# A change to a kernel

A Trainium2 kernel in raw Bass for eight cores. Each change is traced through the code before it is run; then its result is given, and at the end why.

## The inputs

From the reference program:

~~~python
kernel_name = 'mk_sandwich_d1_jaxref_2048_a8a6bc'
def setup_inputs(seed: int = 0):
    np.random.seed(seed)
    _w = jnp.asarray
    def _L0_attn_setup():
        import jax, jax.numpy as jnp
        import numpy as np
        HEADS = 16
        key = jax.random.key(seed)
        ks = jax.random.split(key, 5)
        B, T, D = (2, 2048, 2048)
        s = 0.02
        return {'x': jax.random.normal(ks[0], (B, T, D), dtype=jnp.float32), 'Wq': jax.random.normal(ks[1], (D, D), dtype=jnp.float32) * s, 'Wk': jax.random.normal(ks[2], (D, D), dtype=jnp.float32) * s, 'Wv': jax.random.normal(ks[3], (D, D), dtype=jnp.float32) * s, 'Wo': jax.random.normal(ks[4], (D, D), dtype=jnp.float32) * s}
    _L0_attn_in = _L0_attn_setup()
    def _L0_ffn_setup():
        import jax, jax.numpy as jnp
        import numpy as np
        HIDDEN = 2048
        INTER = 5632
        B, S = (2, 2048)
        def _ternary(key, shape):
            return jax.random.randint(key, shape, -1, 2).astype(jnp.float32)
        key = jax.random.key(seed)
        ks = jax.random.split(key, 7)
        x = jax.random.normal(ks[0], (B, S, HIDDEN), dtype=jnp.float32)
        gate_w = _ternary(ks[1], (INTER, HIDDEN))
        up_w = _ternary(ks[2], (INTER, HIDDEN))
        down_w = _ternary(ks[3], (HIDDEN, INTER))
        gate_s = jax.random.uniform(ks[4], (INTER,), minval=0.01, maxval=0.1, dtype=jnp.float32)
        up_s = jax.random.uniform(ks[5], (INTER,), minval=0.01, maxval=0.1, dtype=jnp.float32)
        down_s = jax.random.uniform(ks[6], (HIDDEN,), minval=0.01, maxval=0.1, dtype=jnp.float32)
        return {'x': x, 'gate_w': gate_w, 'up_w': up_w, 'down_w': down_w, 'gate_s': gate_s, 'up_s': up_s, 'down_s': down_s}
    _L0_ffn_in = _L0_ffn_setup()
    _d = {
        "L0_attn_x": _L0_attn_in["x"],
        "L0_attn_Wq": _L0_attn_in["Wq"],
        "L0_attn_Wk": _L0_attn_in["Wk"],
        "L0_attn_Wv": _L0_attn_in["Wv"],
        "L0_attn_Wo": _L0_attn_in["Wo"],
        "L0_ffn_gate_w": _L0_ffn_in["gate_w"],
        "L0_ffn_up_w": _L0_ffn_in["up_w"],
        "L0_ffn_down_w": _L0_ffn_in["down_w"],
        "L0_ffn_gate_s": _L0_ffn_in["gate_s"],
        "L0_ffn_up_s": _L0_ffn_in["up_s"],
        "L0_ffn_down_s": _L0_ffn_in["down_s"],
    }
    _x0 = _d["L0_attn_x"]
    _d["L0_attn_x"] = jax.random.normal(jax.random.fold_in(jax.random.key(seed), 1), (4, 4096, 2048), dtype=_x0.dtype)
    del _x0
    return _d
~~~

## The kernel

This version passes the check below. Parts that the changes do not touch are left out, as marked.

~~~python
import numpy as np
import concourse.bass as bass
import concourse.mybir as mybir
from concourse.bass_utils import run_bass_kernel_spmd
from contextlib import ExitStack
F32 = mybir.dt.float32
BF16 = mybir.dt.bfloat16
AF = mybir.ActivationFunctionType
ALU = mybir.AluOpType
D = 2048
T = 4096
H = 16
ND = 16
NI = 44
NIG = 11
# ... lines 16 to 19 left out
NA = 18
class Side:
    def __init__(self, k):
        self.k = k
        if k == 0:
# ... lines 25 to 42 stand in the diff
        self.t_own = 128 * self.n_own
        self.chunks = []
        for own, tiles in ((True, self.own), (False, [t for t in self.keys if t not in self.own])):
            for n in range(0, len(tiles), 4):
                self.chunks.append((own, n, tiles[n], len(tiles[n:n + 4])))
        self.col = {t0: (t0 - self.own[0]) for t0, n in self.blocks}
SIDES = (Side(0), Side(1))
NOUT = 128 * max(sd.n_own for sd in SIDES)
ENGS = ("sync", "tensor", "vector", "scalar", "gpsimd")
DMAQ = ("qc",) + tuple(f"qx{i}" for i in range(3)) + ("qw0", "qw1") \
    + ("qcd", "qs0", "qs1", "qs2", "qs3", "qk0", "qk1", "qv0", "qv1", "qwq0", "qwq1", "qcast") \
    + tuple(f"qwo{i}" for i in range(4)) + tuple(f"qr{i}" for i in range(3)) \
    + tuple(f"qy{i}" for i in range(3)) + ("qzs0", "qzs1", "qz0", "qz1") \
    + tuple(f"qg{i}" for i in range(3)) + tuple(f"qd{i}" for i in range(5)) \
    + ("qyl0", "qyl1", "qds", "qdr0", "qdr1") + tuple(f"qo{i}" for i in range(4)) + tuple(f"qf{i}" for i in range(4))
SEMS = ("pe", "dve", "act", "pool") + DMAQ
class Rec:
# ... lines 60 to 65 stand in the diff
            return
        sem, val = ev
        if val <= 0 or self.seen[eng].get(sem, 0) >= val:
            return
        self.seen[eng][sem] = val
        self.items[eng].append(("w", sem, val))
    def op(self, eng, fn, waits=(), inc=None):
        for ev in waits:
            self.wait(eng, ev)
        amt = 0
        if inc is not None:
            amt = 16 if inc in DMAQ else 1
            self.cnt[inc] += amt
        self.items[eng].append(("o", fn, inc, amt))
# ... lines 80 to 85 stand in the diff
    nc = bass.Bass("TRN2", target_bir_lowering=False)
    dts = {}
    for name, shape, dt, kind in [
        ("x", [T, D], F32, "ExternalInput"),
        ("wq", [H, 128, 16 * 128], F32, "ExternalInput"),
        ("wk", [4, 128, 16 * 512], F32, "ExternalInput"),
        ("wv", [4, 128, 16 * 512], F32, "ExternalInput"),
        ("wo", [D, D], F32, "ExternalInput"),
        ("gw", [NIG, 128, 16 * 512], F32, "ExternalInput"),
        ("uw", [NIG, 128, 16 * 512], F32, "ExternalInput"),
        ("dw", [4, 128, NI * 512], F32, "ExternalInput"),
        ("gs2", [128, NI], F32, "ExternalInput"),
        ("us2", [128, NI], F32, "ExternalInput"),
        ("dsb", [128, D], F32, "ExternalInput"),
        ("ident", [128, 128], F32, "ExternalInput"),
        ("ind", [64, NA], F32, "ExternalInput"),
        ("cnt", [128, 40], F32, "ExternalInput"),
        ("side", [1, 1], mybir.dt.int32, "ExternalInput"),
        ("out", [NOUT, D], F32, "ExternalOutput"),
        ("kscr", [H, 128, T], BF16, "Internal"),
        ("vscr", [H, 128, T], BF16, "Internal"),
        ("woc", [D, D], BF16, "Internal"),
        ("gwc", [NIG, 128, 16 * 512], BF16, "Internal"),
        ("uwc", [NIG, 128, 16 * 512], BF16, "Internal"),
        ("dwc", [4, 128, NI * 512], BF16, "Internal"),
        ("yscr", [NOUT // 128, 128, D], F32, "Internal"),
# ... lines 112 to 114 left out
    base = ((nc.sbuf_base + 63) // 64) * 64
    sh = Ctx
    off = base + 204800
    def small(name, shape, dt):
        nonlocal off
        n = shape[1] * (4 if dt == F32 else 2)
# ... lines 121 to 126 stand in the diff
    sh.c64 = small("c64", [64, 128], BF16)
    sh.ind = small("ind_sb", [64, NA], BF16)
    sh.cnt = small("cnt_sb", [128, 40], F32)
    sh.eps = small("eps", [128, 1], F32)
    sh.gs2 = small("gs2_sb", [128, NI], F32)
    sh.us2 = small("us2_sb", [128, NI], F32)
    sh.bna = [small(f"bna{i}", [128, 24], F32) for i in range(2)]
    sh.mva = [small(f"mva{i}", [128, 2], F32) for i in range(2)]
    sh.lva = [small(f"lva{i}", [128, 1], F32) for i in range(2)]
    sh.rsa = [small(f"rsa{i}", [128, 1], F32) for i in range(2)]
    sh.nma = [small(f"nma{i}", [128, 1], F32) for i in range(2)]
    sh.bnb = [small(f"bnb{i}", [128, 24], F32) for i in range(2)]
    sh.mvb = [small(f"mvb{i}", [128, 2], F32) for i in range(2)]
    sh.lvb = [small(f"lvb{i}", [128, 1], F32) for i in range(2)]
    sh.rsb = [small(f"rsb{i}", [128, 1], F32) for i in range(2)]
    sh.bn4 = small("bn4", [128, 96], F32)
    sh.mv4 = small("mv4", [128, 8], F32)
    sh.lv4 = small("lv4", [128, 4], F32)
    sh.rs4 = small("rs4", [128, 4], F32)
# ... lines 146 to 151 stand in the diff
        c = Ctx()
        c.nc, c.d, c.sd, c.r = nc, dts, sd, Rec()
        layout(c, base)
        phase_a(c)
# ... lines 156 to 158 left out
        progs.append(c)
    sems = {}
    with ExitStack() as stack:
        for name in SEMS:
# ... lines 163 to 170 stand in the diff
                            inst = it[1](E)
# ... lines 172 to 182 stand in the diff
            blk.vector(mk("vector"))
            blk.scalar(mk("scalar"))
            blk.gpsimd(mk("gpsimd"))
    return nc
def layout(c, base):
    nc, sd = c.nc, c.sd
    kk = sd.k
    def A(name, shape, dt, offset):
# ... lines 191 to 207 stand in the diff
        o_rz = o_pt + 2048 * sd.npt
        o_zad = o_xs + 16 * K
        o_wq = o_xn
        o_q = o_st
# ... lines 212 to 224 stand in the diff
        c.xlo = A("xlo", [128, D], BF16, offset=o_pt + 12288)
        c.sbig = A("sbig", [128, 32 * 64], BF16, offset=o_pt + 16384)
    c.aall = A("aall", [128, H * sd.t_own], BF16, offset=o_aall)
    c.kh = [A(f"kh{i}", [128, TK], BF16, offset=o_kv[i]) for i in range(2)]
    c.vh = [A(f"vh{i}", [128, TK], BF16, offset=o_kv[i] + 2 * TK) for i in range(2)]
    c.pt = [A(f"pt{i}", [128, 1024], BF16, offset=o_pt + i * 2048) for i in range(sd.npt)]
    c.rz = A("rz", [128, 512], F32, offset=o_rz)
    c.zad = A("zad", [128, 1024], F32, offset=o_zad)
    c.zhi = A("zhi", [128, 512], BF16, offset=o_zad + 4096)
# ... lines 234 to 247 stand in the diff
    c.fall = A("fall", [128, 4 * D], F32, offset=o_oth)
    o_dp = [o_xn, o_xn + 4096, o_st, o_st + 4096, 61440]
    c.dp = [A(f"dp{i}", [128, 4 * 512], BF16, offset=o_dp[i]) for i in range(5)]
    c.dr = [A("dr0", [128, 8 * 2048], BF16, offset=o_w),
            A("dr1", [128, 3 * 2048], BF16, offset=o_oth + 32768)]
    o_yr = [45056, 45056 + 8192, o_oth + 32768 + 12288, o_oth + 32768 + 20480]
    c.yr = [A(f"yr{i}", [128, D], F32, offset=o_yr[i]) for i in range(4)]
    c.yl = [A(f"yl{i}", [128, 1024], F32, offset=o_xs + i * 4096) for i in range(2)]
    c.dsb = A("dsb_sb", [128, D], F32, offset=o_xs + 8192)
    c.sg = [A(f"sg{i}", [128, 512], F32, offset=o_xs + 16384 + i * 2048) for i in range(4)]
def bank(c, i):
    return c.ps[i // 2][:, (i % 2) * 512:(i % 2) * 512 + 512]
def dma(c, eng, sem, out_ap, in_ap, waits=()):
    return c.r.op(eng, lambda E: E.dma_start(out_ap, in_ap), waits=waits, inc=sem)
def mm(c, out, lhsT, rhs, start, stop, waits=(), inc=False):
    return c.r.op("tensor", lambda E: E.matmul(out, lhsT, rhs, start=start, stop=stop),
                  waits=waits, inc="pe" if inc else None)
def tp(c, out, in_, waits=(), inc=False):
    return c.r.op("tensor", lambda E: E.transpose(out, in_, c.idn[:]),
                  waits=waits, inc="pe" if inc else None)
def vop(c, name, *args, waits=(), **kw):
    return c.r.op("vector", lambda E: VEC[name](E, *args, **kw), waits=waits, inc="dve")
def sop(c, name, *args, waits=(), **kw):
    return c.r.op("scalar", lambda E: ACT[name](E, *args, **kw), waits=waits, inc="act")
def pop(c, name, *args, waits=(), **kw):
    return c.r.op("gpsimd", lambda E: VEC[name](E, *args, **kw), waits=waits, inc="pool")
VEC = {
# ... lines 275 to 281 left out
    "causal": lambda E, o, pat, fill: E.affine_select(o, o, pattern=pat, compare_op=ALU.is_ge,
                                                      fill=fill[0], base=0, channel_multiplier=-1),
# ... lines 284 to 292 left out
def cast_list(c):
    d = c.d
    todo = []
    for i in range(4):
        s = slice(i * 512, (i + 1) * 512)
        todo.append((d["woc"].ap()[s, :], d["wo"].ap()[s, :]))
    for g in range(NIG):
        for n in ("gw", "uw"):
            o = d[n + "c"].ap()[g].rearrange("p (a b) -> p a b", a=4)
            i = d[n].ap()[g].rearrange("p (a b) -> p a b", a=4)
            todo.append((o, i))
    for s in range(4):
        for hf in range(2):
            q = slice(hf * 11264, (hf + 1) * 11264)
            o = d["dwc"].ap()[s][:, q].rearrange("p (a b) -> p a b", a=11)
            i = d["dw"].ap()[s][:, q].rearrange("p (a b) -> p a b", a=11)
            todo.append((o, i))
    return todo
def next_cast(c, waits):
    if c.casts:
        o, i = c.casts.pop(0)
        c.ev_cast = dma(c, "gpsimd", "qcast", o, i, waits=waits)
def phase_a(c):
# ... lines 316 to 322 stand in the diff
    pop(c, "memset", c.c64[:], 64.0)
    pop(c, "memset", c.ebig[:], 0.0)
    e0 = r.mark("pool")
    pop(c, "memset", c.ebig[:, 31:32], 1.0, waits=[e0])
    ev_const = pop(c, "memset", c.ebig[:, 63:64], 1.0, waits=[e0])
    ev_w = {}
    ev_x = {}
# ... lines 330 to 336 stand in the diff
    ev_xl = {}
    load_x(0)
    load_x(1)
    load_x(2)
    dma(c, "scalar", "qc", c.idf[:], d["ident"].ap())
    ev_cf = dma(c, "scalar", "qc", c.indf[:], d["ind"].ap())
# ... lines 343 to 349 stand in the diff
        ev_zero = pop(c, "memset", c.sbig[:], 0.0)
    def stats(t):
        if t >= NT:
            return
        if t >= 3:
            load_x(t)
        if t == 3:
            ev_w["k0"] = dma(c, "gpsimd", "qw1", c.wres[1][:], d["wk"].ap()[0], waits=[ev_x[3]])
        b = t % 2
        for k in range(4):
            vop(c, "bn", c.bna[b][:, k * 6:(k + 1) * 6], c.xst[t % 3][:, k * 512:(k + 1) * 512],
                waits=[ev_x[t]])
# ... lines 362 to 365 left out
    def apply(t):
# ... lines 367 to 369 left out
        if t >= n_key:
# ... lines 371 to 373 left out
            ev_apply[t] = vop(c, "stt", c.xsum[:], c.xst[t % 3][:], c.rsa[b][:, 0:1], c.xsum[:],
# ... lines 375 to 403 left out
    def proj_tile(kind, g, cc, i, slot, who):
        own, t0, gt, nt = sd.chunks[cc]
# ... lines 406 to 410 left out
        W = nt * 128
# ... lines 412 to 426 left out
        if kind == "k":
            ev = evac(c, who, c.stg[slot][:, i * W:(i + 1) * W], bank(c, pb)[:, 0:W], w)
        else:
            sv = c.stg[slot][:, 0:4 * W].rearrange("p (h t) -> p h t", h=4)[:, :, i * 128:(i + 1) * 128]
            ev = evac(c, who, sv, bank(c, pb).rearrange("p (h t) -> p h t", h=4), w)
# ... lines 432 to 454 left out
    def proj_unit(kind, g, cc):
        slot = ct["unit"] % (2 if g == 0 else 4)
        ct["unit"] += 1
        own, t0, gt, nt = sd.chunks[cc]
        W = nt * 128
# ... lines 460 to 474 left out
    def tail_sum():
# ... lines 476 to 486 left out
        e = vop(c, "copy", B[:, NA, 0:16], o[:, 0:16], waits=[e, ev_zero])
        e = vop(c, "tt", B[:, NA, 16:32], o[:, 0:16], B[:, NA, 0:16], ALU.subtract, waits=[e])
        c.ev_lump = vop(c, "copy", B[:, NA + 32, :], B[:, NA, :], waits=[e])
# ... lines 490 to 516 left out
    ev_idn = vop(c, "copy", c.idn[:], c.idf[:], waits=[ev_cf])
    ev_ind = vop(c, "copy", c.ind[:], c.indf[:], waits=[ev_cf])
# ... lines 519 to 527 left out
    for g in range(1, 4):
        ev_w[f"v{g}"] = dma(c, "gpsimd", "qw0", c.wres[0][:], d["wv"].ap()[g], waits=[r.mark("pe")])
        for cc in range(nch - 2 if g == 1 else 0, nch):
            if g > 1 and cc % 2 == 1:
                next_cast(c, [r.mark("pe")])
# ... lines 533 to 538 stand in the diff
                next_cast(c, [r.mark("pe")])
            proj_unit("v", g, cc)
        vsum_out(g)
        c.ev_v3 = r.mark("pe")
# ... lines 543 to 547 left out
    c.ev_stores = list(ev_store)
    c.ev_pb = ev_pb
def block_units(t0, nt, npe):
    W = 128 * nt
    per = 1024 // W
    full = [[(u + n, 0, n * W, W) for n in range(per)] for u in range(0, t0 - t0 % per, per)]
    if nt == 4:
# ... lines 555 to 561 left out
    nd = len(full) - npe
# ... lines 563 to 567 left out
def phase_b(c):
    d, r, sd = c.d, c.r, c.sd
    TO = sd.t_own
    TK = 128 * len(sd.keys)
    NPT = sd.npt
    width = [128 * nt for t0, nt in sd.blocks]
    ev_kl, ev_vl, ev_wq = {}, {}, {}
    ev_head_end = {}
    def load_kv(h):
# ... lines 577 to 579 left out
        if h == 0:
            w += c.ev_ln1
        elif h == 1:
            w += [c.ev_v3]
        else:
            w += [ev_head_end[h - 2]]
        ev_kl[h] = dma(c, "sync", f"qk{s}", c.kh[s][:], d["kscr"].ap()[h][:, 0:TK], waits=w)
# ... lines 587 to 593 stand in the diff
    st = {"qbank": c.ev_vs}
    def q_ops(h):
        s = h % 2
        ops = []
        for q0 in range(0, TO, 512):
            for j in range(ND):
                def one(q0=q0, q1=min(q0 + 512, TO), j=j):
                    w = []
                    if j == 0:
                        w = [ev_wq[h], st["qbank"], c.ev_xown]
                    e = mm(c, bank(c, 7)[:, 0:q1 - q0], c.wqh[s][:, j * 128:(j + 1) * 128],
                           c.xown[:, j * TO + q0:j * TO + q1],
                           start=(j == 0), stop=(j == ND - 1), waits=w, inc=(j == ND - 1))
                    if j == ND - 1:
                        ev_qlast[h] = e
                        we = [e] + ([ev_head_end[h - 2]] if h >= 2 else c.ev_stores)
                        st["qbank"] = sop(c, "copy", c.qh[s][:, q0:q1],
                                          bank(c, 7)[:, 0:q1 - q0], waits=we)
                        ev_q[h] = st["qbank"]
                ops.append(one)
        return ops
# ... lines 615 to 622 stand in the diff
    steps = []
    for bi, (h, n) in enumerate(blocks):
        t0, nt = sd.blocks[n]
        us = block_units(t0, nt, sd.npe[t0])
        for k, u in enumerate(us):
            steps.append((bi, h, n, k, u, k == len(us) - 1))
    N = len(steps)
    per_head = N // H
    ev_qk, ev_exp, ev_sel, ev_pvm, ev_zac, ev_zmm = {}, {}, {}, {}, {}, {}
    ev_last_pv, ev_mul, ev_zlo, ev_zbc, ev_rz = {}, {}, {}, {}, {}
    ev_lnread = {}
    end_step = {}
    for s, (bi, h, n, k, u, last) in enumerate(steps):
        if last:
# ... lines 637 to 645 stand in the diff
        return c.ps[s % 2]
    def by_pe(s):
        return steps[s][4][3]
    def qk(s):
        bi, h, n, k, u, last = steps[s]
        K, Q = c.kh[h % 2], c.qh[h % 2]
        o = S(s)
        q0 = 128 * (sd.blocks[n][0] - sd.own[0])
        w = [ev_kl[h], ev_q[h]]
        w += [ev_exp[s - 2]] if s >= 2 else c.ev_pb
        for m, (kt, c0, pc, pw) in enumerate(u[0]):
            ev_qk[s] = mm(c, o[:, pc:pc + pw], K[:, kt * 128:(kt + 1) * 128],
                          Q[:, q0 + c0:q0 + c0 + pw], start=True, stop=True,
                          waits=w if m == 0 else (), inc=(m == len(u[0]) - 1))
    def exp(s):
        bi, h, n, k, u, last = steps[s]
        P, o = c.pt[s % NPT], S(s)
        w = [ev_qk[s]]
        if s >= NPT:
            w += [ev_pvm[s - NPT], ev_zac.get(s - NPT), ev_zmm.get(s - NPT)]
# ... lines 666 to 669 left out
        if u[2]:
            a, st_ = u[2]
            v = P[:, a:a + 2 * st_].rearrange("p (a b) -> p a b", a=2)[:, :, 0:128]
            ev_sel[s] = pop(c, "causal", v, [[0, 2], [1, 128]], c.one, waits=[ev_exp[s]])
    def skipped(n):
        t0, nt = sd.blocks[n]
        return c.ind[:, sd.col[t0]:sd.col[t0] + nt].unsqueeze(2).to_broadcast([64, nt, 128])
    def pv(s):
        bi, h, n, k, u, last = steps[s]
        V, P = c.vh[h % 2], c.pt[s % NPT]
        W = width[n]
# ... lines 681 to 695 left out
    def zmm(s):
        bi, h, n, k, u, last = steps[s]
        P = c.pt[s % NPT]
        W = width[n]
# ... lines 700 to 712 left out
    def zbc(bi):
        W = width[blocks[bi][1]]
        zb = bank(c, 6)[:, 0:W]
        mm(c, zb, c.onesb[:], c.zhi[:, 0:W], start=False, stop=False, waits=[ev_zlo[bi]])
        ev_zbc[bi] = mm(c, zb, c.onesb[:], c.zlo[:, 0:W], start=False, stop=True, inc=True)
    def zacc(s):
        bi, h, n, k, u, last = steps[s]
        P, Z = c.pt[s % NPT], c.zad
        W = width[n]
# ... lines 722 to 737 left out
    def combine(bi):
        Z = c.zad
        W = width[blocks[bi][1]]
        half = 512
        while half >= W:
# ... lines 743 to 748 left out
    def lnexp(bi):
        W = width[blocks[bi][1]]
# ... lines 751 to 753 left out
    def mul(bi):
        h, n = blocks[bi]
        W = width[n]
        a0 = h * TO + 128 * (sd.blocks[n][0] - sd.own[0])
        ev_mul[bi] = vop(c, "tt", c.aall[:, a0:a0 + W], bank(c, 4 + bi % 2)[:, 0:W], c.rz[:, 0:W],
                         ALU.mult, waits=[ev_rz[bi], ev_last_pv[bi], c.ev_a_pe])
    fill = []
    zlag = 4
    for s in range(N + 8):
        if s < N:
            bi, h, n, k, u, last = steps[s]
# ... lines 765 to 770 stand in the diff
                    next_cast(c, [r.mark("pe")])
                    if sd.k == 0:
                        next_cast(c, [r.mark("pe")])
            qk(s)
        if 2 <= s < N + 2:
# ... lines 776 to 791 stand in the diff
            exp(s)
        for b in at_ln.get(s, ()):
            lnexp(b)
        if 1 <= s < N + 1 and not by_pe(s - 1):
            zacc(s - 1)
            if by_pe(s):
                combine(steps[s][0])
    while c.casts:
        next_cast(c, [])
    c.ev_q_done = ev_qlast[H - 1]
    c.ev_head14 = ev_head_end[H - 2]
    c.ev_b_pe = r.mark("pe")
    c.ev_b_dve = r.mark("dve")
    c.ev_b_act = r.mark("act")
    c.ev_b_pool = r.mark("pool")
    c.ev_mulof = {}
    for i, (t0, nt) in enumerate(sd.blocks):
        for t in range(nt):
            c.ev_mulof[t0 + t - sd.own[0]] = ev_mul[nb - len(sd.blocks) + i]
    c.ev_exp_last = ev_exp[N - 1]
def phase_w(c):
    d, r, sd = c.d, c.r, c.sd
    TO = sd.t_own
    tiles = [t0 + t - sd.own[0] for t0, nt in sd.blocks for t in range(nt)]
    NW = len(tiles)
    c.tiles = tiles
    place = [(b, k) for b, m in enumerate(sd.ffn) for k in range(m)]
    c.first = [place.index((b, 0)) for b in range(len(sd.ffn))]
    ev_wo = []
    for ds in range(4):
        ev_wo.append(dma(c, "sync", f"qwo{ds}",
                         c.wo[:].rearrange("p (h o) -> p h o", h=H)[:, :, ds * 512:(ds + 1) * 512],
                         d["woc"].ap().rearrange("(h p) o -> p h o", p=128)[:, :, ds * 512:(ds + 1) * 512],
                         waits=[c.ev_q_done, c.ev_cast]))
    ev_xl, ev_yst, ev_rs, ev_y, ev_z, ev_tp, ev_ev, ev_zst = {}, {}, {}, {}, {}, {}, {}, {}
    ev_stt = {}
    def load_x(n):
        if n >= NW:
            return
        t = tiles[n]
        if sd.k == 0 and n < 3:
            w = [c.ev_b_dve, c.ev_b_pe, c.ev_b_act]
        elif n < 2:
            w = [c.ev_head14]
        elif n == 2:
            w = [c.ev_b_dve, c.ev_b_pe]
# ... lines 838 to 844 stand in the diff
    def wo_mm(n):
        t = tiles[n]
        for ds in range(4):
            b = ring(n, ds)
            for h in range(H):
                w = []
                if h == 0:
                    w = [ev_wo[ds], c.ev_mulof[t], ev_bank.get(b), c.ev_exp_last]
                    if b >= 4:
                        w += [c.ev_b_dve]
                e = mm(c, bank(c, b), c.aall[:, h * TO + t * 128:h * TO + (t + 1) * 128],
                       c.wo[:, h * D + ds * 512:h * D + (ds + 1) * 512],
                       start=(h == 0), stop=(h == H - 1), waits=w, inc=(h == H - 1))
            ev_mm[(n, ds)] = e
    ev_mm = {}
    def post(n):
        s2, s3 = n % 2, n % 3
        t = tiles[n]
        X = c.xy[s3]
        for ds in range(4):
            vop(c, "bn", c.bna[s2][:, ds * 6:(ds + 1) * 6], bank(c, ring(n, ds)), waits=[ev_mm[(n, ds)]])
# ... lines 866 to 871 left out
        for ds in range(4):
# ... lines 873 to 877 left out
        ev_yst[n] = dma(c, "scalar", f"qy{s3}", d["yscr"].ap()[t], X[:], waits=[ev_stt[n]])
        for ds in range(4):
# ... lines 880 to 887 left out
    def turn(n):
        s2 = n % 2
        t = tiles[n]
        for hf in range(2):
            ob = bank(c, 6 + hf).bitcast(BF16)
            for jj in range(8):
                j = hf * 8 + jj
                w = []
                if jj == 0:
                    w = [ev_z[n], ev_ev.get((n - 1, hf)), c.ev_b_act]
                e = tp(c, ob[:, jj * 128:(jj + 1) * 128], c.zn[s2][:, j * 128:(j + 1) * 128],
                       waits=w, inc=(jj == 7))
            ev_tp[n] = e
            w = [e, ev_zst.get(n - 2)]
            ev_ev[(n, hf)] = sop(c, "copy", c.zst[s2][:, hf * 1024:(hf + 1) * 1024], ob, waits=w)
        blk, k = place[n]
        ev_zst[n] = dma(c, "scalar", f"qzs{s2}",
                        d["zscr"].ap()[blk][:, 0:2048 * sd.ffn[blk]].rearrange(
                            "p (j t) -> p j t", j=16)[:, :, k * 128:(k + 1) * 128],
                        c.zst[s2][:].rearrange("p (j t) -> p j t", j=16),
# ... lines 908 to 912 left out
    c.ev_slab = {}
    for n in range(NW):
        wo_mm(n)
        if n >= 1:
# ... lines 917 to 928 stand in the diff
    c.ev_zst, c.ev_yst, c.ev_ev, c.ev_bankw, c.ev_tpw, c.ev_zw = ev_zst, ev_yst, ev_ev, ev_bank, ev_tp, ev_z
def phase_c(c):
    d, r, sd = c.d, c.r, c.sd
    NB = len(sd.ffn)
    L = c.NW - 1
    slabs = [(b, ig, n) for b in range(NB) for ig in range(NIG) for n in ("gw", "uw")]
    ev_slab_done, ev_dp, ev_dp_done = {}, {}, {}
# ... lines 936 to 942 stand in the diff
        b, ig, n = slabs[k]
        s = k % 3
        w = [ev_slab_done[k - 3]] if k >= 3 else [c.ev_w_pe]
        ev_slab[k] = dma(c, "sync", f"qg{s}", c.slab[s][:], d[n + "c"].ap()[ig], waits=w)
    def load_dp(k):
        if k >= NB * 44 or k in ev_dp:
            return
        s = k % 5
        if k >= 5:
            w = [ev_dp_done[k - 5]]
        else:
            w = [c.ev_w_pe, c.ev_zst[L - 1], c.ev_zst[L], c.ev_tpw[L]]
        kk = k % 44
        ds, q = kk // 11, kk % 11
        ev_dp[k] = dma(c, "sync", f"qd{s}", c.dp[s][:],
                       d["dwc"].ap()[ds][:, q * 2048:(q + 1) * 2048], waits=w)
    def load_zt(b):
        if b >= NB:
            return
        last = c.first[b] + sd.ffn[b] - 1
# ... lines 963 to 972 stand in the diff
    ev_bank[7] = None
    ev_sg = [None] * 4
    ev_h = {}
    ev_hall_free = c.ev_w_pe
    ev_dsb = None
    ev_fst = [None] * 4
# ... lines 979 to 987 left out
    def last_quarter(b, ev_dr, ev_yr):
        W = 128 * sd.ffn[b]
        nt = sd.ffn[b]
        for t in range(nt):
            F = c.fall[:, t * D:(t + 1) * D]
            Y = c.yr[t]
            row = c.tiles[c.first[b] + t]
            for i in range(NI):
                part, off = (0, i * 512) if i < 32 else (1, (i - 32) * 512)
                w = [ev_bank[4 + t]] if i == 0 else []
                if t == 0:
                    w.append(ev_dr[part])
                e = mm(c, bank(c, 4 + t), c.hall[:, i * W + t * 128:i * W + (t + 1) * 128],
                       c.dr[part][:, off:off + 512], start=(i == 0), stop=(i == NI - 1),
                       waits=w, inc=(i == NI - 1))
            ev = vop(c, "tt", F[:, 1536:2048], bank(c, 4 + t), c.dsb[:, 1536:2048], ALU.mult,
                     waits=[e, ev_dsb, ev_fst[t]])
            ev = vop(c, "bn", c.bn4[:, t * 24 + 18:t * 24 + 24], F[:, 1536:2048], waits=[ev])
            mv, lv, rs = c.mv4[:, 2 * t:2 * t + 2], c.lv4[:, t:t + 1], c.rs4[:, t:t + 1]
            ev = vop(c, "agg", mv, c.bn4[:, t * 24:(t + 1) * 24], waits=[ev])
            e1 = sop(c, "act", lv, mv[:, 1:2], AF.Ln, bias=c.eps[:, 0:1], waits=[ev])
            e1 = sop(c, "act", rs, lv, AF.Exp, scale=-0.5, waits=[e1])
            e2 = vop(c, "stt", c.nma[t % 2][:], mv[:, 0:1], -1.0, rs, ALU.mult, ALU.mult, waits=[e1])
            for hf in range(2):
                sl = slice(hf * 1024, (hf + 1) * 1024)
                e3 = sop(c, "act", Y[:, sl], Y[:, sl], AF.Identity, bias=c.nma[t % 2][:, 0:1],
                         waits=[e2, ev_yr[t]])
                e4 = vop(c, "stt", F[:, sl], F[:, sl], rs, Y[:, sl], ALU.mult, ALU.add, waits=[e3])
                ev = dma(c, "sync", f"qf{t}", d["out"].ap()[row * 128:(row + 1) * 128, sl], F[:, sl],
                         waits=[e4])
            ev_out.append(ev)
    for b in range(NB):
# ... lines 1020 to 1025 stand in the diff
                for j in range(ND):
                    w = []
                    if j == 0:
                        w = [c.ev_zt[b], ev_slab[k], ev_bank[jj]]
                    e = mm(c, bank(c, jj)[:, 0:W], c.slab[k % 3][:, j * 512 + jj * 128:j * 512 + (jj + 1) * 128],
                           c.zt[b % 2][:, j * W:(j + 1) * W],
                           start=(j == 0), stop=(j == ND - 1), waits=w, inc=(j == ND - 1))
                it = ig * 4 + jj
                w = [e, ev_sg[jj]]
                if b == 0 and ig == 0:
                    w += slot_free(2)
                ev_silu[jj] = sop(c, "act", c.sg[jj][:, 0:W], bank(c, jj)[:, 0:W], AF.Silu,
                                  scale=c.gs2[:, it:it + 1], waits=w)
                ev_bank[jj] = ev_silu[jj]
            ev_slab_done[k] = e
            if b == 0 and ig == 0:
                c.turn_last()
                ev_bank[6] = c.ev_ev[(L, 0)]
                ev_bank[7] = c.ev_ev[(L, 1)]
                ev_dsb = dma(c, "sync", "qds", c.dsb[:], d["dsb"].ap(),
                             waits=slot_free(1))
            load_slab(k + 3)
            for jj in range(4):
                for j in range(ND):
                    w = []
                    if j == 0:
                        w = [ev_slab[k + 1], ev_bank[4 + jj]]
                    e = mm(c, bank(c, 4 + jj)[:, 0:W],
                           c.slab[(k + 1) % 3][:, j * 512 + jj * 128:j * 512 + (jj + 1) * 128],
                           c.zt[b % 2][:, j * W:(j + 1) * W],
                           start=(j == 0), stop=(j == ND - 1), waits=w, inc=(j == ND - 1))
                it = ig * 4 + jj
                ev_h[it] = vop(c, "stt", c.hall[:, it * W:(it + 1) * W], bank(c, 4 + jj)[:, 0:W],
                               c.us2[:, it:it + 1], c.sg[jj][:, 0:W], ALU.mult, ALU.mult,
                               waits=[e, ev_silu[jj], ev_hall_free])
                ev_sg[jj] = ev_h[it]
                ev_bank[4 + jj] = ev_h[it]
            ev_slab_done[k + 1] = e
            if ig < NIG - 1:
# ... lines 1065 to 1083 stand in the diff
                kd = b * 44 + ds * 11 + q
                for ii in range(4):
                    i = q * 4 + ii
                    for t in range(nt):
                        w = []
                        if i == 0:
                            w.append(ev_bank[b0 + t])
                        if t == 0:
                            w += [ev_dp[kd], ev_h[i]]
                        fin = ii == 3 and t == nt - 1
                        e = mm(c, bank(c, b0 + t), c.hall[:, i * W + t * 128:i * W + (t + 1) * 128],
                               c.dp[kd % 5][:, ii * 512:(ii + 1) * 512],
                               start=(i == 0), stop=(i == NI - 1), waits=w,
                               inc=(fin or i == NI - 1))
                        if i == NI - 1:
# ... lines 1099 to 1109 stand in the diff
                    load_zt(b + 2)
            for t in range(nt):
# ... lines 1112 to 1117 stand in the diff
        em = r.mark("dve")
        for t in range(nt):
            vop(c, "agg", c.mv4[:, 2 * t:2 * t + 2], c.bn4[:, t * 24:(t + 1) * 24], waits=[em])
        em = r.mark("dve")
        var = c.mv4[:, 0:2 * nt].rearrange("p (t k) -> p t k", k=2)[:, :, 1:2].rearrange("p t k -> p (t k)")
        e1 = sop(c, "act", c.lv4[:, 0:nt], var, AF.Ln, bias=c.eps[:, 0:1], waits=[em])
        e1 = sop(c, "act", c.rs4[:, 0:nt], c.lv4[:, 0:nt], AF.Exp, scale=-0.5, waits=[e1])
        for t in range(nt):
            F = c.fall[:, t * D:(t + 1) * D]
            row = c.tiles[f0 + t]
            ea = vop(c, "ts", F, F, c.mv4[:, 2 * t:2 * t + 1], c.rs4[:, t:t + 1],
                     ALU.subtract, ALU.mult, waits=[e1, em])
            for hf in range(2):
                n = (f0 + t) * 2 + hf
                w = [ev_ya[n - 2]] if n >= 2 else slot_free(0)
                w.append(c.ev_yst[f0 + t])
                el = dma(c, "gpsimd", f"qyl{hf}", c.yl[hf][:],
                         d["yscr"].ap()[row][:, hf * 1024:(hf + 1) * 1024], waits=w)
                FF = c.fall[:, t * D + hf * 1024:t * D + (hf + 1) * 1024]
                ev_ya[n] = pop(c, "tt", FF, FF, c.yl[hf][:], ALU.add, waits=[el, ea])
            ev_fst[t] = dma(c, "gpsimd", f"qo{t}", d["out"].ap()[row * 128:(row + 1) * 128, :], F,
# ... lines 1139 to 1142 left out
def kernel(L0_attn_x, L0_attn_Wq, L0_attn_Wk, L0_attn_Wv, L0_attn_Wo,
# ... lines 1144 to 1151 left out
    wq = cols(L0_attn_Wq, 128)
    wk = cols(L0_attn_Wk, 512)
    wv = cols(L0_attn_Wv, 512)
    wo = np.ascontiguousarray(np.asarray(L0_attn_Wo, dtype=f))
    gw = cols(np.asarray(L0_ffn_gate_w, dtype=f).T, 512)
    uw = cols(np.asarray(L0_ffn_up_w, dtype=f).T, 512)
    dwT = np.asarray(L0_ffn_down_w, dtype=f).T
    dw = np.ascontiguousarray(dwT.reshape(NI, 128, 4, 512).transpose(2, 1, 0, 3)).reshape(4, 128, NI * 512)
    gs2 = np.ascontiguousarray(np.asarray(L0_ffn_gate_s, dtype=f).reshape(NI, 128).T)
    us2 = np.ascontiguousarray(np.asarray(L0_ffn_up_s, dtype=f).reshape(NI, 128).T)
    dsb = np.ascontiguousarray(np.broadcast_to(np.asarray(L0_ffn_down_s, dtype=f), (128, D)))
    ident = np.eye(128, dtype=f)
    tabs = []
    for sd in SIDES:
        after = np.zeros((32, NA), dtype=f)
        for q, t in enumerate(sd.own):
            after[t + 1:, q] = 1.0
        cnt = np.zeros((5, 8), dtype=f)
        for n, (t0, nt) in enumerate(sd.blocks):
            col = after.sum(0)[t0 - sd.own[0]:t0 - sd.own[0] + nt]
            cnt[n] = np.tile(col * nt / 8.0, 8 // nt)
        tabs.append((np.concatenate([after, after]),
                     np.ascontiguousarray(np.broadcast_to(cnt.reshape(1, 40), (128, 40)))))
    if "nc" not in _NC_CACHE:
        _NC_CACHE["nc"] = build_nc()
    nc = _NC_CACHE["nc"]
# ... lines 1178 to 1184 stand in the diff
    out = np.empty((4, T, D), dtype=f)
    for core in range(8):
        b, sd = core // 2, SIDES[core % 2]
        out[b, 128 * sd.own[0]:128 * sd.own[0] + sd.t_own, :] = res.results[core]["out"][:sd.t_own]
    return out
~~~

## The check

Each version is built for the chip and then run in the instruction-level simulator with its race detector on. The run must end, and the outputs must be finite and agree with the reference within bounds. A version can fail by a data race, a semaphore race, a deadlock, NaN or inf, wrong values, a read of memory that it has not written, or a refusal by the build. The simulator fills memory that was never written with NaN and refuses most reads of bytes that still belong to an earlier tile.

## Change 1, to the kernel above

~~~diff
--- before.py
+++ after.py
@@ -25,18 +25,18 @@
             self.own = list(range(NA))
             self.order = list(range(NT))
             self.blocks = [(4, 4), (8, 4), (12, 4), (16, 2), (0, 4)]
-            self.npe = {4: 1, 8: 1, 12: 2, 16: 1, 0: 0}
+            self.npe = {4: 1, 8: 2, 12: 2, 16: 2, 0: 0}
+            self.lag = {4: 2, 8: 2, 12: 1, 16: 0, 0: 2}
             self.ffn = [4, 4, 4, 3, 3]
             self.npt = 6
-            self.fill = 4
         else:
             self.own = list(range(NA, NT))
             self.order = self.own + list(range(NA))
             self.blocks = [(18, 4), (22, 4), (26, 4), (30, 2)]
             self.npe = {18: 2, 22: 3, 26: 3, 30: 2}
+            self.lag = {18: 3, 22: 3, 26: 3, 30: 3}
             self.ffn = [4, 4, 3, 3]
             self.npt = 7
-            self.fill = 2
         self.keys = list(range(self.own[-1] + 1))
         self.tail = [t for t in self.order if t not in self.keys]
         self.n_own = len(self.own)
@@ -60,6 +60,7 @@
     def __init__(self):
         self.items = {e: [] for e in ENGS}
         self.cnt = {s: 0 for s in SEMS}
+        self.common = {e: 0 for e in ENGS}
         self.seen = {e: {} for e in ENGS}
     def wait(self, eng, ev):
         if ev is None:
@@ -80,6 +81,8 @@
         return (inc, self.cnt[inc]) if inc else None
     def mark(self, sem):
         return (sem, self.cnt[sem])
+    def split(self):
+        self.common = {e: len(self.items[e]) for e in ENGS}
 class Ctx:
     pass
 def build_nc():
@@ -121,6 +124,7 @@
         t = nc.alloc_sbuf_tensor_at(name, shape, dt, offset=off)
         off += (n + 31) // 32 * 32
         return t
+    sh.one = []
     sh.idn = small("idn", [128, 128], BF16)
     sh.onesb = small("onesb", [128, 128], BF16)
     sh.ebig = small("ebig", [128, 96], BF16)
@@ -146,6 +150,11 @@
     sh.nms = small("nms", [128, 1], F32)
     sh.vs = small("vs", [64, D], BF16)
     assert off <= nc.sbuf_top, f"SBUF overflow: {off} > {nc.sbuf_top}"
+    A = nc.alloc_sbuf_tensor_at
+    sh.wres = [A(f"wres{i}", [128, 16 * 512], BF16, offset=base + 131072 + i * 16384) for i in range(2)]
+    sh.xst = [A(f"xst{i}", [128, D], F32, offset=base + 163840 + i * 8192) for i in range(3)]
+    sh.idf = A("idf", [128, 128], F32, offset=base + 196608)
+    sh.indf = A("indf", [64, NA], F32, offset=base + 196608 + 512)
     sh.ps = [nc.alloc_psum_tensor(f"ps{i}", [128, 1024], F32) for i in range(4)]
     progs = []
     for sd in SIDES:
@@ -163,8 +172,8 @@
             sems[name] = stack.enter_context(nc.semaphore(name))
         with nc.Block() as blk:
             def mk(ename):
-                def emit(E, c):
-                    for it in c.r.items[ename]:
+                def emit(E, items):
+                    for it in items:
                         if it[0] == "w":
                             E.wait_ge(sems[it[1]], it[2])
                         else:
@@ -172,11 +181,14 @@
                             if it[2] is not None:
                                 inst.then_inc(sems[it[2]], it[3])
                 def f(E):
+                    n = progs[0].r.common[ename]
+                    assert n == progs[1].r.common[ename]
+                    emit(E, progs[0].r.items[ename][:n])
                     side = E.value_load(dts["side"].ap())
                     with E.If(side < 1):
-                        emit(E, progs[0])
+                        emit(E, progs[0].r.items[ename][n:])
                     with E.Else():
-                        emit(E, progs[1])
+                        emit(E, progs[1].r.items[ename][n:])
                 return f
             blk.sync(mk("sync"))
             blk.tensor(mk("tensor"))
@@ -191,17 +203,17 @@
         return nc.alloc_sbuf_tensor_at(f"{name}_{kk}", shape, dt, offset=base + offset)
     K = 1024
     TK = 128 * len(sd.keys)
+    o_w, o_xs, o_xn, o_st = 128 * K, 160 * K, 184 * K, 192 * K
     if kk == 0:
-        o_w, o_xs, o_xn, o_st = 72 * K, 104 * K, 128 * K, 136 * K
-        o_aall = 72 * K
-        o_kv = [144 * K, 144 * K + 2 * 2 * TK]
-        o_pt = 144 * K + 8 * TK
+        o_aall = 128 * K
+        o_kv = [72 * K, 72 * K + 2 * 2 * TK]
+        o_pt = 72 * K + 8 * TK
         o_rz = o_pt + 2048 * sd.npt
         o_zad = o_rz + 2048
         o_wq = o_zad + 6144
         o_q = o_wq + 8192
+        assert o_q + 4 * sd.t_own <= o_aall
     else:
-        o_w, o_xs, o_xn, o_st = 128 * K, 160 * K, 184 * K, 192 * K
         o_aall = 64 * K
         o_kv = [o_xs, o_w]
         o_pt = o_w + 16 * K
@@ -212,13 +224,9 @@
         c.xoth = A("xoth", [128, ND * 128 * NA], BF16, offset=2 * ND * sd.t_own)
     assert o_q + 4 * sd.t_own <= 200 * K
     c.xown = A("xown", [128, ND * sd.t_own], BF16, offset=0)
-    c.wres = [A(f"wres{i}", [128, 16 * 512], BF16, offset=o_w + i * 16384) for i in range(2)]
-    c.xst = [A(f"xst{i}", [128, D], F32, offset=o_xs + i * 8192) for i in range(3)]
     c.xn = [A(f"xn{i}", [128, D], BF16, offset=o_xn + i * 4096) for i in range(2)]
     o_sg = [o_st, o_st + 4096, o_xs + 16384, o_xs + 20480]
     c.stg = [A(f"stg{i}", [128, 4 * 512], BF16, offset=o_sg[i]) for i in range(4)]
-    c.idf = A("idf", [128, 128], F32, offset=o_st)
-    c.indf = A("indf", [64, NA], F32, offset=o_st + 512)
     if sd.tail:
         c.xsum = A("xsum", [128, D], F32, offset=o_pt)
         c.xhi = A("xhi", [128, D], BF16, offset=o_pt + 8192)
@@ -234,14 +242,16 @@
     c.zlo = A("zlo", [128, 512], BF16, offset=o_zad + 5120)
     c.wqh = [A(f"wqh{i}", [128, 16 * 128], BF16, offset=o_wq + i * 4096) for i in range(2)]
     c.qh = [A(f"qh{i}", [128, sd.t_own], BF16, offset=o_q + i * 2 * sd.t_own) for i in range(2)]
-    o_w, o_xs, o_xn, o_st = 128 * K, 160 * K, 184 * K, 192 * K
+    o_xy = 72 * K if kk == 0 else o_xs
     c.wo = A("wo_sb", [128, H * D], BF16, offset=0)
-    c.xy = [A(f"xy{i}", [128, D], F32, offset=o_xs + i * 8192) for i in range(3)]
-    c.zn = [A(f"zn{i}", [128, D], BF16, offset=o_xn + i * 4096) for i in range(2)]
-    c.zst = [A(f"zst{i}", [128, 16 * 128], BF16, offset=o_st + i * 4096) for i in range(2)]
+    c.xy = [A(f"xy{i}", [128, D], F32, offset=o_xy + i * 8192) for i in range(3)]
+    c.zn = [A(f"zn{i}", [128, D], BF16, offset=o_xy + 24 * K + i * 4096) for i in range(2)]
+    c.zst = [A(f"zst{i}", [128, 16 * 128], BF16, offset=o_xy + 32 * K + i * 4096) for i in range(2)]
     o_oth = 64 * K
     c.hall = A("hall", [128, NI * 512], BF16, offset=0)
     o_sl = [o_w + 16384, 45056, o_oth + 49152]
+    if kk == 0:
+        o_sl.reverse()
     c.slab = [A(f"slab{i}", [128, 16 * 512], BF16, offset=o_sl[i]) for i in range(3)]
     o_zt = [o_w, o_oth + 32768]
     c.zt = [A(f"zt{i}", [128, 16 * 512], BF16, offset=o_zt[i]) for i in range(2)]
@@ -316,7 +326,6 @@
     d, r, sd = c.d, c.r, c.sd
     c.casts = cast_list(c)
     n_key = len(sd.keys)
-    c.one = []
     c.r.op("gpsimd", lambda E: c.one.append(E.to_reg(1.0)))
     pop(c, "memset", c.eps[:], EPS)
     pop(c, "memset", c.onesb[:], 1.0)
@@ -330,7 +339,7 @@
     def load_x(t):
         w = [ev_apply[t - 3]] if t >= 3 else []
         ev_x[t] = dma(c, "sync", f"qx{t % 3}", c.xst[t % 3][:],
-                      d["x"].ap()[sd.order[t] * 128:(sd.order[t] + 1) * 128, :], waits=w)
+                      d["x"].ap()[t * 128:(t + 1) * 128, :], waits=w)
     ev_apply = {}
     ev_rs = {}
     ev_tp = {}
@@ -343,7 +352,8 @@
     for name, t in (("cnt", c.cnt), ("gs2", c.gs2), ("us2", c.us2)):
         c.ev_c = dma(c, "scalar", "qcd", t[:], d[name].ap())
     sop(c, "act", c.lva[1][:], c.eps[:], AF.Ln, waits=[ev_const])
-    ev_w["v0"] = dma(c, "gpsimd", "qw0", c.wres[0][:], d["wv"].ap()[0], waits=[ev_x[1]])
+    ev_w["v0"] = dma(c, "gpsimd", "qw0", c.wres[0][:], d["wv"].ap()[0])
+    r.split()
     if sd.tail:
         pop(c, "memset", c.xsum[:], 0.0)
         pop(c, "memset", c.nms[:], 0.0)
@@ -533,6 +543,8 @@
             proj_unit("k", g - 1, cc)
         if g == 1:
             c.ev_ln1 = [ev_apply[NT - 1], ev_xl[(n_key - 1, 1)]]
+            c.ev_wq0 = [dma(c, "gpsimd", f"qwq{h}", c.wqh[h][:], d["wq"].ap()[h], waits=c.ev_ln1)
+                        for h in range(2)]
         ev_w[f"k{g}"] = dma(c, "gpsimd", "qw1", c.wres[1][:], d["wk"].ap()[g], waits=[r.mark("pe")])
         for cc in range(nch):
             if cc % 2 == 1:
@@ -587,7 +599,7 @@
         ev_vl[h] = dma(c, "sync", f"qv{s}", c.vh[s][:], d["vscr"].ap()[h][:, 0:TK])
     def load_wq(h):
         s = h % 2
-        w = list(c.ev_ln1) if h < 2 else [ev_qlast[h - 2]]
+        w = [ev_qlast[h - 2]]
         ev_wq[h] = dma(c, "gpsimd", f"qwq{s}", c.wqh[s][:], d["wq"].ap()[h], waits=w)
     ev_qlast = {}
     ev_q = {}
@@ -615,8 +627,7 @@
     c.ev_xown = c.ev_ln1[1]
     load_kv(0)
     load_kv(1)
-    load_wq(0)
-    load_wq(1)
+    ev_wq.update(enumerate(c.ev_wq0))
     for f in q_ops(0):
         f()
     blocks = [(h, n) for h in range(H) for n in range(len(sd.blocks))]
@@ -637,9 +648,11 @@
             end_step[bi] = s
     nb = len(blocks)
     all_pe = [t0 == 0 for t0, nt in sd.blocks]
-    at_ln, at_mul = {}, {}
+    at_sum, at_ln, at_mul = {}, {}, {}
     for b in range(nb):
-        late = 2 if all_pe[blocks[b][1]] else 0
+        late = sd.lag[sd.blocks[blocks[b][1]][0]]
+        if not all_pe[blocks[b][1]]:
+            at_sum.setdefault(end_step[b] + 2 + late, []).append(b)
         at_ln.setdefault(end_step[b] + 3 + late, []).append(b)
         at_mul.setdefault(end_step[b] + 4 + late, []).append(b)
     def S(s):
@@ -765,6 +778,7 @@
             if s % per_head == 0:
                 if h + 1 < H:
                     fill.extend(q_ops(h + 1))
+                    n_fill = len(fill)
                 if h + 2 < H:
                     load_wq(h + 2)
                 if h >= 1:
@@ -776,16 +790,16 @@
             pv(s - 2)
             if by_pe(s - 2) and not all_pe[steps[s - 2][2]]:
                 zmm(s - 2)
-                if steps[s - 2][5]:
-                    zbc(steps[s - 2][0])
         if zlag <= s < N + zlag and all_pe[steps[s - zlag][2]]:
             zmm(s - zlag)
+        for b in at_sum.get(s, ()):
+            zbc(b)
         if s < N and s % per_head == 2 and 1 <= h < H - 1:
             load_kv(h + 1)
-        if s < N:
-            for _ in range(sd.fill):
-                if fill:
-                    fill.pop(0)()
+        if s < N and fill:
+            left = n_fill - n_fill * (s % per_head + 1) // (per_head - 2)
+            while fill and len(fill) > left:
+                fill.pop(0)()
         for b in at_mul.get(s, ()):
             mul(b)
         if s < N:
@@ -838,7 +852,7 @@
         else:
             w = [ev_yst[n - 3], ev_z[n - 3]]
         ev_xl[n] = dma(c, "sync", f"qr{n % 3}", c.xy[n % 3][:],
-                       d["x"].ap()[(sd.own[0] + t) * 128:(sd.own[0] + t + 1) * 128, :], waits=w)
+                       d["x"].ap()[t * 128:(t + 1) * 128, :], waits=w)
     def ring(n, ds):
         return (4 * n + ds + 2) % 6
     ev_bank = {}
@@ -917,12 +931,13 @@
             turn(n - 1)
         post(n)
         load_x(n + 3)
+        if n == 4:
+            c.ev_slab[0] = dma(c, "sync", "qg0", c.slab[0][:], d["gwc"].ap()[0],
+                               waits=[c.ev_b_pe, c.ev_b_dve, c.ev_b_act, c.ev_b_pool, c.ev_cast])
         if n == 4 and sd.k == 1:
             c.ev_zt[0] = dma(c, "sync", "qz0", c.zt[0][:, 0:2048 * sd.ffn[0]],
                              d["zscr"].ap()[0][:, 0:2048 * sd.ffn[0]],
                              waits=[ev_zst[2], ev_zst[3], c.ev_b_pe])
-            c.ev_slab[0] = dma(c, "sync", "qg0", c.slab[0][:], d["gwc"].ap()[0],
-                               waits=[c.ev_b_pe, c.ev_b_dve, c.ev_b_act, c.ev_b_pool, c.ev_cast])
     c.NW = NW
     c.ev_w_pe = ev_mm[(NW - 1, 3)]
     c.turn_last = lambda: turn(NW - 1)
@@ -936,7 +951,7 @@
     ev_slab = c.ev_slab
     def slot_free(i):
         n = max(n for n in range(c.NW) if n % 3 == i)
-        return [c.ev_yst[n], c.ev_zw[n]]
+        return [c.ev_yst[n], c.ev_zw[n], c.ev_w_pe]
     def load_slab(k):
         if k >= len(slabs) or k in ev_slab:
             return
@@ -963,10 +978,11 @@
         w = [c.ev_zst[last - 1], c.ev_zst[last], c.ev_w_pe]
         if b >= 2:
             w.append(ev_up_done[b - 2])
-        if last == L:
-            w.append(c.ev_zst[L])
+        if b == 1:
+            w += [c.ev_zst[L - 1], c.ev_zst[L], c.ev_tpw[L]]
         n = 2048 * sd.ffn[b]
         c.ev_zt[b] = dma(c, "sync", f"qz{b % 2}", c.zt[b % 2][:, 0:n], d["zscr"].ap()[b][:, 0:n], waits=w)
+    all_slots = slot_free(0) + slot_free(1) + slot_free(2)
     ev_up_done = {}
     ev_bank = {b: c.ev_bankw.get(b) for b in range(6)}
     ev_bank[6] = None
@@ -1020,6 +1036,16 @@
         nt = sd.ffn[b]
         W = 128 * nt
         f0 = c.first[b]
+        lastb = b == NB - 1
+        ev_dr, ev_yr = [None] * 2, [None] * nt
+        early = range(0, 4) if b % 2 == 1 else range(8, 11)
+        def load_dr(q, ev):
+            part, o = (0, q) if q < 8 else (1, q - 8)
+            ev_dr[part] = dma(c, "sync", f"qdr{part}", c.dr[part][:, o * 2048:(o + 1) * 2048],
+                              d["dwc"].ap()[3][:, q * 2048:(q + 1) * 2048], waits=[ev])
+        def load_yr(t):
+            ev_yr[t] = dma(c, "sync", f"qf{t}", c.yr[t][:], d["yscr"].ap()[c.tiles[f0 + t]],
+                           waits=[ev_up_done[b], c.ev_yst[f0 + t]])
         for ig in range(NIG):
             k = 2 * (b * NIG + ig)
             for jj in range(4):
@@ -1065,19 +1091,24 @@
                 load_slab(k + 4)
             if b == 0 and ig == 0:
                 load_zt(1)
+            if lastb and ig == 2:
+                for q in early:
+                    load_dr(q, ev_up_done[b - 1])
+            if ig == NIG - 3:
+                for q in range(5):
+                    load_dp(b * 44 + q)
             if ig == NIG - 1:
                 ev_up_done[b] = e
-                for q in range(5):
-                    load_dp(b * 44 + q)
         ev_stat = {}
-        lastb = b == NB - 1
+        rest = []
         if lastb:
-            ev_dr = []
-            for n, (q0, q1) in enumerate(((0, 8), (8, 11))):
-                ev_dr.append(dma(c, "sync", f"qdr{n}", c.dr[n][:],
-                                 d["dwc"].ap()[3][:, q0 * 2048:q1 * 2048], waits=[ev_up_done[b]]))
-            ev_yr = [dma(c, "sync", f"qf{t}", c.yr[t][:], d["yscr"].ap()[c.tiles[f0 + t]],
-                         waits=[ev_up_done[b], c.ev_yst[f0 + t]]) for t in range(nt)]
+            for q in range(11):
+                if q not in early:
+                    rest.append(lambda q=q: load_dr(q, ev_up_done[b]))
+                if q % 3 == 2 and q // 3 < nt:
+                    rest.append(lambda t=q // 3: load_yr(t))
+            if nt == 4:
+                rest.append(lambda: load_yr(3))
         for ds in range(3 if lastb else 4):
             b0 = 4 * (ds % 2)
             for q in range(11):
@@ -1099,11 +1130,13 @@
                             sl = slice(t * D + ds * 512, t * D + (ds + 1) * 512)
                             ev_bank[b0 + t] = vop(c, "tt", c.fall[:, sl], bank(c, b0 + t),
                                                   c.dsb[:, ds * 512:(ds + 1) * 512], ALU.mult,
-                                                  waits=[e, ev_dsb, ev_fst[t]])
+                                                  waits=[e, ev_dsb, ev_fst[t]] + (all_slots if b == 0 else []))
                             ev_stat[(t, ds)] = ev_bank[b0 + t]
                 ev_dp_done[kd] = e
                 if ds * 11 + q + 5 < (33 if lastb else 44):
                     load_dp(kd + 5)
+                if rest and (ds * 11 + q) % 2 == 1:
+                    rest.pop(0)()
                 if ds == 0 and q == 8:
                     for n in range(3):
                         load_slab(2 * NIG * (b + 1) + n)
@@ -1112,6 +1145,8 @@
                 vop(c, "bn", c.bn4[:, t * 24 + ds * 6:t * 24 + ds * 6 + 6],
                     c.fall[:, t * D + ds * 512:t * D + (ds + 1) * 512], waits=[ev_stat[(t, ds)]])
         if lastb:
+            while rest:
+                rest.pop(0)()
             last_quarter(b, ev_dr, ev_yr)
             break
         ev_hall_free = e
@@ -1178,7 +1213,8 @@
     in_maps = []
     for core in range(8):
         b, k = core // 2, core % 2
-        in_maps.append(dict(x=np.ascontiguousarray(x[b]), wq=wq, wk=wk, wv=wv, wo=wo, gw=gw, uw=uw, dw=dw,
+        rows = np.concatenate([np.arange(128 * t, 128 * t + 128) for t in SIDES[k].order])
+        in_maps.append(dict(x=np.ascontiguousarray(x[b][rows]), wq=wq, wk=wk, wv=wv, wo=wo, gw=gw, uw=uw, dw=dw,
                             gs2=gs2, us2=us2, dsb=dsb, ident=ident, ind=tabs[k][0], cnt=tabs[k][1],
                             side=np.array([[k]], dtype=np.int32)))
     res = run_bass_kernel_spmd(nc, in_maps, core_ids=list(range(8)))
~~~

### Trace

1. The hunks, in order.
- `Side`: `npe` changes for side 0, `lag` replaces `fill`.
- `Rec.split`, `emit`, `f`: a common prefix runs before `value_load` and `If`.
- `sh.one`, `sh.wres`, `sh.xst`, `sh.idf`, `sh.indf` become shared.
- `layout`: side 0 moves kv/pt/rz/zad/wqh/qh to 72K, `aall` to 128K, xy/zn/zst to 72K, and reverses `o_sl`.
- `load_x` reads row `t`; the host reorders x.
- v0 loses its wait; `ev_wq0` is issued in phase A.
- `at_sum` delays `zbc`; the fill rate becomes proportional.
- `slab[0]` is loaded at n == 4 on both sides; `slot_free`, `load_zt` and `all_slots` change.
- dp, dr and yr loads move.

2. Is the prefix identical on both sides? It holds `to_reg`, memsets of shared smalls, `load_x(0..2)` into the shared `xst`, the idf/indf/cnt/gs2/us2 loads, the Ln, and v0 into `wres[0]`. The row is now `t*128`, free of `sd.order`. Shared addresses are 131072, 163840 and 196608, equal to `o_w`, `o_xs` and `o_st` on both sides. `sh = Ctx` is the class, so `c.one` is one list, filled once before the branch. `ev_zero` and the tail memsets stand after `r.split()`. The assertion holds. v0 writes a buffer with no earlier user.

3. x order. Side 1: `order = own + ...`, so rows 0..13 are tiles 18..31. `load_x(t)` in phase A reads the same tile as before, and phase W's `t*128` with t relative to `own[0]` does too. Side 0 is the identity. The host concatenates 32 tiles, 4096 rows, matching `[T, D]`.

4. Side 0 bytes. `t_own` = 2304. xown is 0..73728. kv is 73728..92160, pt (6) to 104448, rz to 106496, zad/zhi/zlo to 112640, wqh to 120832, qh to 130048, which is under 131072. aall is 131072..204800, exactly 200K. In phase A xsum starts at 92160, xhi at 100352, xlo at 104448, sbig at 108544 and ends at 112640, just below wqh. So the early `ev_wq0` cannot touch sbig. On side 1 wqh lies on xn; `ev_ln1` is the last apply and the evacuation of the last transpose half, so PE has finished reading xn.

5. aall over wres/xst/xn/stg: the relative offsets are those of 72K..144K before. stg stores are waited by the first q copy on ScalarE; ScalarE is strict FIFO per the Trainium skill (TensorE page), the later rz is behind it, and `mul` waits `ev_rz`. Ordered.

6. Phase W, side 0: xy 72K..96K, zn 96K..104K, zst 104K..112K lie on kv, pt, rz, zad and wqh[0]. The first three x loads wait `ev_b_dve, ev_b_pe, ev_b_act`. Pool's causal select precedes the PE read of the same P. zn values need the loaded x, and zst follows the transposes. aall at 128K is untouched. `slab[0]` = 112K..128K lies on wqh/qh only; it waits all four phase B marks and `ev_cast`. zst ends at 112K.

7. Phase C, side 0. slab[1] at 44K (wo) and slab[2] at 144K (aall) wait `ev_w_pe`. zt[0] at 128K waits it too. Does zt[1], 96K..112K, hit zn and zst? `load_zt(1)` runs after `turn_last` and waits `ev_zst[L-1]`, `ev_zst[L]`, `ev_tpw[L]`: both stores and the last transpose. fall, 64K..96K, covers xy: `all_slots` gives the last yst and z of each slot for every b == 0 write, four tiles by four quarters. yl, dsb and sg at 160K..184K now lie on aall; `slot_free` gained `c.ev_w_pe`, used by all three. dp at 184K and 60K waits it as well.

8. Last block. Side 0: b = 4, early q 8..10 fill dr[1], 96K..108K, i.e. zt[1], last read by b = 3; the wait is `ev_up_done[3]`. Side 1: b = 3, early q 0..3 fill 128K..144K, zt[0], last read by b = 2. The rest waits `ev_up_done[b]`, so slab regions are free. Is every piece issued? Side 0 has 8 dr + 3 yr = 11 entries, side 1 has 10; 16 pops occur in 33 steps. Lambdas bind q and t. Final `ev_dr` is the full total of each qdr semaphore, so a partial fill by several DMAs cannot satisfy it.

9. dp at ig == 8: k >= 5 waits `ev_dp_done[k-5]`, recorded in the previous b. Every wait names an event recorded earlier, so no cycle.

10. Delayed `zbc`. Bank 6 is shared, and the zone between blocks matters: can the next block's zmm start before `zbc`? Unit order in `block_units` is partly omitted. Side 0 full units: 2, 4, 6, 4, 0; DVE full units now 1, 2, 4, 2. If diagonals were summed by PE, block 4's first zmm would fall at end+4 of block 0, before block 0's last zmm (also end+4) in the starting code, which passes with `npe[4]` = 1. So diagonals of these blocks appear to precede the PE units on DVE. Then 4→8 has four DVE units: combine at end+5, zmm at end+7, against zbc at end+4 and Ln at end+5. 12→16: combine end+4, zbc end+3; zmm end+6, Ln end+4. 16→0: zmm end+5, Ln end+3. Side 1, lag 3, tightest 26→30: nd 5 and one diagonal unit, combine at end+7, zbc end+5, Ln end+6, zmm end+9. Closed on that reading.

11. mul against pv two blocks on, in banks 4/5: the need is len(next) >= lag + 2. Block 16: 2 >= 2. Block 0: 4 >= 4. Block 4: 6; block 12: 5 >= 3. Last mul is N-1+4+3 = N+6, within `range(N + 8)`.

12. Fill: side 0 has 25 steps, 80 ops, 3, 6, 10, 13, 17; the first copy falls at step 4, after `ev_head_end` of the previous head. Emptied at step 22. Side 1: 64 ops, first copy at step 11. `ev_qlast[h]` exists when `load_wq(h+2)` runs.

13. The riskiest access is the delayed `zbc` in bank 6 on side 0, then zt[1] over zn/zst, closed by `ev_tpw[L]` and both `ev_zst`. No fault is found in printed lines; the lag values fit the tight bounds exactly. The forecast is a pass, with the omitted unit order as the remaining doubt.

Verdict before the run: it passes the check (chance of passing: 82 in 100).

### Result

The version passed the check. It also gave the right result on a Trainium2 chip.

## Why change 1 passed

A near version read memory that it had not written, or went out of bounds:

~~~text
RuntimeError: Attempt to read data for sbuf tensor xst0_1_150 (id: 113) accessed memory that's potentially conflicting with
  - xst0_0_79 (line 198, 
~~~

From that version to this one:

~~~diff
--- before.py
+++ after.py
@@ -82,5 +82,5 @@
     def mark(self, sem):
         return (sem, self.cnt[sem])
-    def fork(self):
+    def split(self):
         self.common = {e: len(self.items[e]) for e in ENGS}
 class Ctx:
@@ -151,4 +151,9 @@
     sh.vs = small("vs", [64, D], BF16)
     assert off <= nc.sbuf_top, f"SBUF overflow: {off} > {nc.sbuf_top}"
+    A = nc.alloc_sbuf_tensor_at
+    sh.wres = [A(f"wres{i}", [128, 16 * 512], BF16, offset=base + 131072 + i * 16384) for i in range(2)]
+    sh.xst = [A(f"xst{i}", [128, D], F32, offset=base + 163840 + i * 8192) for i in range(3)]
+    sh.idf = A("idf", [128, 128], F32, offset=base + 196608)
+    sh.indf = A("indf", [64, NA], F32, offset=base + 196608 + 512)
     sh.ps = [nc.alloc_psum_tensor(f"ps{i}", [128, 1024], F32) for i in range(4)]
     progs = []
@@ -220,11 +225,7 @@
     assert o_q + 4 * sd.t_own <= 200 * K
     c.xown = A("xown", [128, ND * sd.t_own], BF16, offset=0)
-    c.wres = [A(f"wres{i}", [128, 16 * 512], BF16, offset=o_w + i * 16384) for i in range(2)]
-    c.xst = [A(f"xst{i}", [128, D], F32, offset=o_xs + i * 8192) for i in range(3)]
     c.xn = [A(f"xn{i}", [128, D], BF16, offset=o_xn + i * 4096) for i in range(2)]
     o_sg = [o_st, o_st + 4096, o_xs + 16384, o_xs + 20480]
     c.stg = [A(f"stg{i}", [128, 4 * 512], BF16, offset=o_sg[i]) for i in range(4)]
-    c.idf = A("idf", [128, 128], F32, offset=o_st)
-    c.indf = A("indf", [64, NA], F32, offset=o_st + 512)
     if sd.tail:
         c.xsum = A("xsum", [128, D], F32, offset=o_pt)
@@ -353,5 +354,5 @@
     sop(c, "act", c.lva[1][:], c.eps[:], AF.Ln, waits=[ev_const])
     ev_w["v0"] = dma(c, "gpsimd", "qw0", c.wres[0][:], d["wv"].ap()[0])
-    r.fork()
+    r.split()
     if sd.tail:
         pop(c, "memset", c.xsum[:], 0.0)
~~~

The place where it could most easily break is the new common prefix. `f` emits `progs[0].r.items[ename][:n]` for both sides, while side 1's remaining items come from `progs[1]`. So the first three x tiles, `idf`, `indf` and `wres[0]` are written through side 0's handles and read on side 1 through side 1's. The assertion compares only the two lengths, not the handles. What keeps it right is `sh.wres`, `sh.xst`, `sh.idf` and `sh.indf`, allocated once before `for sd in SIDES`, so both programs record one tensor per buffer. The host's reordered rows make `load_x` name the same DRAM rows on both sides.

In the near version `layout` allocated them once per side. Its message names a read of `xst0_1` against `xst0_0`, which is the first x buffer under side 1's name and side 0's. Side 0's prefix had filled it, and side 1's tensor had no write of its own. The rule comes from the message and the check: the simulator refuses most reads of bytes still belonging to another tensor, even at an equal address. The `fork` to `split` rename is inert. Whether the near version would have harmed a chip is not run; with equal addresses, harmless is likely.

The moved regions hold by their waits, such as `ev_tpw[L]` for `zt[1]` and `all_slots` for `fall`.

The trace in hindsight. Step 2 decided it: it found `load_x(0..2)` going "into the shared `xst`" and one `c.one` list. It argued mainly from equal addresses and prefix contents, and never said that separate handles at those addresses would be refused; step 13 ranked `zbc` as riskiest instead. The byte sums of step 4, the 11 and 10 entries of step 8 and the 80 and 64 operations of step 12 recount correctly. Step 10 rested on a guess about the left-out order in `block_units`, and steps 11 and 12 on unit counts from there. The pass settles the printed schedule's doubt for the simulator, and the chip run gave the right result.

To carry over. When a prefix recorded for one program is emitted for several, check that every buffer it fills is the same tensor handle in each program that later reads it; equal addresses and equal item counts are not enough for this simulator.
